# Attention output projection accumulated directly in row layout, with the transposed buffer and its transpose jobs removed

A Trainium2 kernel in raw Bass, reviewed for correctness before it was run.

## The reference

~~~python
import numpy as np
import jax
import jax.numpy as jnp
def _softmax(x, axis=-1):
    return jax.nn.softmax(x, axis=axis)
def _gelu(x):
    return jax.nn.gelu(x, approximate=True)
def _silu(x):
    return jax.nn.silu(x)
def _sigmoid(x):
    return jax.nn.sigmoid(x)
def _layernorm(x, axis=-1, eps=1e-05):
    m = jnp.mean(x, axis=axis, keepdims=True)
    v = jnp.var(x, axis=axis, keepdims=True)
    return (x - m) / jnp.sqrt(v + eps)
def _scatter_add(tgt, idx, src, axis=0):
    return tgt.at[idx].add(src)
def _segment_sum(src, seg, n):
    return jax.ops.segment_sum(src, seg, n)
kernel_name = 'mk_flamingo_gated_d1_seqx_r4_baa6c3'
def setup_inputs(seed: int=0):
    np.random.seed(seed)
    _w = jnp.asarray
    def _rec_inputs():
        import jax
        import jax.numpy as jnp
        _rk = jax.random.key(seed)
        x = -0.0002928 + 1 * jax.random.normal(jax.random.fold_in(_rk, 1), (64, 128, 256), jnp.float32)
        _lenS = 128 - jax.random.randint(jax.random.fold_in(_rk, 7), (64,), 0, max(1, 128 // 4) + 1, jnp.int32)
        _lenS2 = 128 - jax.random.randint(jax.random.fold_in(_rk, 8), (64,), 0, max(1, 128 // 4) + 1, jnp.int32)
        _ctx_1024P = jax.random.normal(jax.random.fold_in(_rk, 11), (64, 16, 256), jnp.float32)
        _ctx_1024c = jax.random.dirichlet(jax.random.fold_in(_rk, 511), 0.3 * jnp.ones((16,), jnp.float32), (64, 128))
        _ctx_1024t = jnp.einsum('bsk,bkd->bsd', _ctx_1024c, _ctx_1024P)
        _ctx_1024t = _ctx_1024t * jax.lax.rsqrt(jnp.mean(jnp.square(_ctx_1024t)) + 1e-12) * 0.953939
        ctx_1024 = -1.39393e-06 + 0.999914 * (_ctx_1024t + 0.3 * jax.random.normal(jax.random.fold_in(_rk, 611), (64, 128, 256), jnp.float32))
        _validS = jnp.arange(128)[None, :] < _lenS[:, None]
        _validS2 = jnp.arange(128)[None, :] < _lenS2[:, None]
        _causal = jnp.tril(jnp.ones((128, 128), dtype=bool))
        mask_BxS2_bf0 = jnp.logical_not(jnp.ones((64, 128), dtype=bool))
        _g = jax.random.normal(jax.random.fold_in(_rk, 9001), (2, 1), jnp.float32)
        _g = jnp.sign(_g) * jnp.maximum(jnp.abs(_g), 1.0) + (_g == 0) * 1.0
        g_xattn = _g[0]
        g_ffn = _g[1]
        return (x, ctx_1024, mask_BxS2_bf0, g_xattn, g_ffn)
    x, ctx_1024, mask_BxS2_bf0, g_xattn, g_ffn = _rec_inputs()
    def _L0_xattn_setup():
        import jax, jax.numpy as jnp
        import numpy as np
        DIM = 256
        HEADS = 16
        DIM_HEAD = 64
        INNER = HEADS * DIM_HEAD
        B, N = (2, 512)
        SCALE = DIM_HEAD ** (-0.5)
        key = jax.random.key(seed)
        ks = jax.random.split(key, 9)
        s_in = 1.0 / np.sqrt(DIM)
        s_inner = 1.0 / np.sqrt(INNER)
        return {'q': jax.random.normal(ks[0], (B, N, DIM), jnp.float32), 'k': jax.random.normal(ks[1], (B, N, DIM), jnp.float32), 'v': jax.random.normal(ks[2], (B, N, DIM), jnp.float32), 'Wq': jax.random.normal(ks[3], (DIM, INNER), jnp.float32) * s_in, 'Wk': jax.random.normal(ks[4], (DIM, INNER), jnp.float32) * s_in, 'Wv': jax.random.normal(ks[5], (DIM, INNER), jnp.float32) * s_in, 'Wo': jax.random.normal(ks[6], (INNER, DIM), jnp.float32) * s_inner, 'bo': jax.random.normal(ks[7], (DIM,), jnp.float32) * s_inner, 'mask': jnp.zeros((B, N), dtype=bool)}
    _L0_xattn_all = _L0_xattn_setup()
    _L0_xattn_in = {k: v for k, v in _L0_xattn_all.items() if k in ('Wq', 'Wk', 'Wv', 'Wo', 'bo')}
    del _L0_xattn_all
    def _L0_ffn_setup():
        import jax, jax.numpy as jnp
        import numpy as np
        BLOCK = 32
        W_BITS = 4
        ACT_BITS = 16
        def act_qdq(x):
            qmax = 2.0 ** (ACT_BITS - 1) - 1.0
            scale = jnp.maximum(jnp.max(jnp.abs(x)) / qmax, 1e-12)
            return jnp.clip(jnp.round(x / scale), -qmax - 1.0, qmax) * scale
        def fixed_qdq_u16(x):
            scale = 1.0 / 65536.0
            return jnp.clip(jnp.round(x / scale), 0.0, 65535.0) * scale
        def lpbq_dequant(w):
            O, I = w.shape
            qmax = 2.0 ** (W_BITS - 1) - 1.0
            wb = w.reshape(O, I // BLOCK, BLOCK)
            s = jnp.maximum(jnp.max(jnp.abs(wb), axis=-1, keepdims=True) / qmax, 1e-12)
            wq = jnp.clip(jnp.round(wb / s), -qmax - 1.0, qmax) * s
            return wq.reshape(O, I)
        key = jax.random.key(seed)
        k1, k2, k3, k4 = jax.random.split(key, 4)
        B, S, H, I = (2, 1024, 256, 768)
        x = jax.random.normal(k1, (B, S, H), jnp.float32)
        w_gate = jax.random.normal(k2, (I, H), jnp.float32) * 0.02
        w_up = jax.random.normal(k3, (I, H), jnp.float32) * 0.02
        w_down = jax.random.normal(k4, (H, I), jnp.float32) * 0.02
        return {'x': x, 'w_gate': w_gate, 'w_up': w_up, 'w_down': w_down}
    _L0_ffn_all = _L0_ffn_setup()
    _L0_ffn_in = {k: v for k, v in _L0_ffn_all.items() if k in ('w_gate', 'w_up', 'w_down')}
    del _L0_ffn_all
    return {'x': x, 'ctx_1024': ctx_1024, 'mask_BxS2_bf0': mask_BxS2_bf0, 'g_xattn': g_xattn, 'g_ffn': g_ffn, 'L0_xattn_Wq': _L0_xattn_in['Wq'], 'L0_xattn_Wk': _L0_xattn_in['Wk'], 'L0_xattn_Wv': _L0_xattn_in['Wv'], 'L0_xattn_Wo': _L0_xattn_in['Wo'], 'L0_xattn_bo': _L0_xattn_in['bo'], 'L0_ffn_w_gate': _L0_ffn_in['w_gate'], 'L0_ffn_w_up': _L0_ffn_in['w_up'], 'L0_ffn_w_down': _L0_ffn_in['w_down']}
def reference(x, ctx_1024, mask_BxS2_bf0, g_xattn, g_ffn, L0_xattn_Wq, L0_xattn_Wk, L0_xattn_Wv, L0_xattn_Wo, L0_xattn_bo, L0_ffn_w_gate, L0_ffn_w_up, L0_ffn_w_down):
    import jax
    import jax.numpy as jnp
    def _L0_xattn_ref(q, k, v, Wq, Wk, Wv, Wo, bo, mask):
        import jax, jax.numpy as jnp
        import numpy as np
        DIM = 256
        HEADS = 16
        DIM_HEAD = 64
        INNER = HEADS * DIM_HEAD
        B, N = (2, 512)
        SCALE = DIM_HEAD ** (-0.5)
        b, n, _ = q.shape
        h, d = (HEADS, DIM_HEAD)
        def split_heads(x):
            return x.reshape(b, n, h, d).transpose(0, 2, 1, 3)
        qh = split_heads(q @ Wq)
        kh = split_heads(k @ Wk)
        vh = split_heads(v @ Wv)
        dots = jnp.einsum('bhid,bhjd->bhij', qh, kh) * SCALE
        mask_value = -jnp.finfo(dots.dtype).max
        dots = jnp.where(mask[:, None, None, :], mask_value, dots)
        causal = jnp.triu(jnp.ones((n, n), dtype=bool), k=1)
        dots = jnp.where(causal[None, None, :, :], mask_value, dots)
        attn = jax.nn.softmax(dots, axis=-1)
        out = jnp.einsum('bhij,bhjd->bhid', attn, vh)
        out = out.transpose(0, 2, 1, 3).reshape(b, n, h * d)
        return out @ Wo + bo
    def _L0_ffn_ref(x, w_gate, w_up, w_down):
        import jax, jax.numpy as jnp
        import numpy as np
        BLOCK = 32
        W_BITS = 4
        ACT_BITS = 16
        def act_qdq(x):
            qmax = 2.0 ** (ACT_BITS - 1) - 1.0
            scale = jnp.maximum(jnp.max(jnp.abs(x)) / qmax, 1e-12)
            return jnp.clip(jnp.round(x / scale), -qmax - 1.0, qmax) * scale
        def fixed_qdq_u16(x):
            scale = 1.0 / 65536.0
            return jnp.clip(jnp.round(x / scale), 0.0, 65535.0) * scale
        def lpbq_dequant(w):
            O, I = w.shape
            qmax = 2.0 ** (W_BITS - 1) - 1.0
            wb = w.reshape(O, I // BLOCK, BLOCK)
            s = jnp.maximum(jnp.max(jnp.abs(wb), axis=-1, keepdims=True) / qmax, 1e-12)
            wq = jnp.clip(jnp.round(wb / s), -qmax - 1.0, qmax) * s
            return wq.reshape(O, I)
        x = act_qdq(x)
        up = act_qdq(x @ lpbq_dequant(w_up).T)
        gate = act_qdq(x @ lpbq_dequant(w_gate).T)
        sig = fixed_qdq_u16(jax.nn.sigmoid(gate))
        gate = act_qdq(gate * sig)
        o = act_qdq(gate * up)
        return o @ lpbq_dequant(w_down).T
    x = x + jnp.tanh(g_xattn[0]) * _L0_xattn_ref(_layernorm(x, axis=-1), ctx_1024, ctx_1024, L0_xattn_Wq, L0_xattn_Wk, L0_xattn_Wv, L0_xattn_Wo, L0_xattn_bo, mask_BxS2_bf0)
    x = x + jnp.tanh(g_ffn[0]) * _L0_ffn_ref(_layernorm(x, axis=-1), L0_ffn_w_gate, L0_ffn_w_up, L0_ffn_w_down)
    return x
_drawn_inputs = setup_inputs
def setup_inputs(seed=0):
    import zlib
    import numpy as np
    out = dict(_drawn_inputs(seed))
    spreads = {}
    factors = {}
    for name, (base, spread) in spreads.items():
        noise = np.random.default_rng([zlib.crc32(name.encode()), seed]).standard_normal(out[name].shape)
        drawn = base * np.exp(spread * noise) if base else spread * noise
        out[name] = jnp.asarray(drawn.astype(out[name].dtype))
    for name, factor in factors.items():
        out[name] = (out[name] * factor).astype(out[name].dtype)
    return out
~~~

## The kernel before

This version passed the check below.

Parts that the change does not touch are left out, as marked.

~~~python
from contextlib import ExitStack
import concourse.bass as bass
from concourse import mybir
ALU = mybir.AluOpType
ACT = mybir.ActivationFunctionType
F32 = mybir.dt.float32
F32R = mybir.dt.float32r
I16 = mybir.dt.int16
U16 = mybir.dt.uint16
U8 = mybir.dt.uint8
X = mybir.AxisListType.X
ABSMAX = bass.bass_isa.ReduceOp.absmax
P = 128
NB = 4
HD = 64
SCALE = HD ** -0.5
FMAX = 3.4028234663852886e38
EPS = 1e-5
QMAX = 32767.0
TINY = 1e-12
WBLOCK = 32
WQMAX = 7.0
def split(hi, lo):
    return [(hi, hi), (lo, hi), (hi, lo)]
def wait(eng, s, n):
    if not isinstance(n, int) or n > 0:
        eng.wait_ge(s, n)
def attention(nc, x, ctx, mask, g_xattn, wq, wk, wv, wo, bo, w_ffn, ident, x1_d, xn2_d, w_raw, amax_x):
    B, S, D = x.shape
    INNER = wq.shape[1]
    assert S == P and D == 2 * P and INNER % P == 0 and B % NB == 0
    KC = D // P
    NC = INNER // P
    G = B // NB
    U = G * NC
    T = NB * P
    VH = 512
    assert NC == 8 and INNER == 2 * VH
    YC = 3
    jobs = []
    for c in range(NC):
        jobs += [(c, "q", 0)]
        if c == NC - 1:
            jobs += [(c, "t", n) for n in range(KC)]
        jobs += [(c, "k", 0)]
        if c < 2:
            jobs += [(c, "v", 2 * c), (c, "v", 2 * c + 1)]
        elif c < 6:
            jobs += [(c, "v", NB + c - 2)]
        if c == YC:
            jobs += [(c, "y", 0), (c, "y", 1)]
    jobs += [(NC - 1, "t", n) for n in range(KC, 2 * KC)]
    NJ = len(jobs)
    FIRST = 2 * KC
    y_at = jobs.index((YC, "y", 0))
    last_k = jobs.index((NC - 1, "k", 0))
    assert NJ % 2 == 0 and FIRST % 2 == 0 and y_at % 2 == 0
    def first_job(n):
        return NJ - FIRST + n
    def jobs_of(c, kind):
        return [(i, n) for i, (cc, k, n) in enumerate(jobs) if cc == c and k == kind]
    def nth(g, i):
        if isinstance(g, int) and g == G:
            return i % 2, NJ // 2 * G - 1
        skipped = 0 if isinstance(g, int) and (g < 0 or (g == 0 and i < y_at)) else 1
        if isinstance(g, int) and g == G - 1 and i == last_k:
            skipped += KC // 2
        return i % 2, (FIRST + i) // 2 + (NJ // 2) * g - skipped
    with ExitStack() as st:
        def sb(name, shape, dt=F32):
            return st.enter_context(nc.sbuf_tensor(name, shape, dt))
        def sem(name):
            return st.enter_context(nc.semaphore(name))
# ... lines 74 to 86 left out
        probT = sb("probT", [P, 2, NB, P])
        neg_max = sb("neg_max", [P, 2, NB])
        psums = sb("psums", [P, 2, NB])
        rsums = sb("rsums", [P, 2, NB])
        o_hi = sb("o_hi", [P, T], F32R)
        o_lo = sb("o_lo", [P, T], F32R)
        yT_sb = sb("yT_sb", [P, KC, T])
        mask_u8 = sb("mask_u8", [P, NB, P], U8)
        mask_add = sb("mask_add", [P, NB, P])
        causal = sb("causal", [P, P])
        x1 = sb("x1", [P, NB, D])
        xn2 = sb("xn2", [P, NB, D])
        bo_g = sb("bo_g", [P, D])
# ... lines 100 to 108 left out
        rstd2 = sb("rstd2", [P, NB])
        mhalf = sb("mhalf", [P, NB])
        proj = [st.enter_context(nc.psum_tensor(f"proj{b}", [P, T], F32)) for b in range(2)]
        score = [st.enter_context(nc.psum_tensor(f"score{h}", [P, NB, P], F32)) for h in range(2)]
        trans = st.enter_context(nc.psum_tensor("trans", [P, NB, P], F32))
        pv = st.enter_context(nc.psum_tensor("pv", [P, NB, P], F32))
        yT = [st.enter_context(nc.psum_tensor(f"yT{n}", [P, T], F32)) for n in range(KC)]
        w_loaded = [sem(f"w{n}_loaded") for n in "qkvo"]
        w_high = sem("w_high")
        w_ready = sem("w_ready")
        small_loaded = sem("small_loaded")
        x_loaded = sem("x_loaded")
        ctx_loaded = sem("ctx_loaded")
# ... lines 122 to 140 left out
        normed = sem("normed")
        transposed = sem("transposed")
        probT_copied = [sem(f"probT_copied{h}") for h in range(2)]
        pv_done = sem("pv_done")
        out_high = sem("out_high")
        out_split = sem("out_split")
        yT_copied = sem("yT_copied")
        wo_done = sem("wo_done")
        stats2_done = sem("stats2_done")
        var2_ready = sem("var2_ready")
        rstd2_ready = sem("rstd2_ready")
        xn2_ready = sem("xn2_ready")
        x1_stored = sem("x1_stored")
        xn2_stored = sem("xn2_stored")
        W1 = w_raw.shape[1] // 3
        NBLK = W1 // WBLOCK
# ... lines 157 to 159 left out
        w_inv = sb("w_inv", [P, NBLK])
        ffn_loaded = sem("ffn_loaded")
        dequantised = sem("dequantised")
        def wait_x1(eng, g):
            if isinstance(g, int) and g == 0:
                return
            for i, n in jobs_of(YC, "y"):
                b, before = nth(g, i)
                eng.wait_ge(copied[b], before + 1)
        def drive(eng, step):
            for c in range(NC):
                step(0, c)
            with eng.Fori(1, G - 1) as i:
                for c in range(NC):
                    step(i, c)
# ... lines 175 to 187 left out
        def _(sp):
# ... lines 189 to 192 left out
            def load_mask(g):
                rows = mask[bass.ds(g * NB, NB)].rearrange("(o b) k -> o b k", o=1)
                sp.dma_start(mask_u8[:], rows.broadcast_to([P, NB, P])).then_inc(mask_loaded, 16)
            def load_w(n):
                w = (wq, wk, wv, wo)[n]
# ... lines 198 to 202 left out
            load_w(1)
            sp.dma_start(tg[:], g_xattn.rearrange("(o n) -> o n", o=1).broadcast_to([P, 1])).then_inc(small_loaded, 16)
            sp.dma_start(bo_g[:], bo.rearrange("(o n) -> o n", o=1).broadcast_to([P, D])).then_inc(small_loaded, 16)
            load_mask(0)
# ... lines 207 to 209 left out
            def store(g):
                wait_x1(sp, g + 1)
                sp.dma_start(x1_d[:, g], x1[:]).then_inc(x1_stored, 16)
                sp.wait_ge(xn2_ready, NB * (g + 1))
                sp.dma_start(xn2_d[:, g], xn2[:]).then_inc(xn2_stored, 16)
            def load_next(g):
                sp.wait_ge(mask_ready, g + 1)
                sp.wait_ge(projected[1], nth(g, 1)[1])
                load_ctx(g + 1)
                load_mask(g + 1)
# ... lines 220 to 235 left out
        def _(gp):
            gp.memset(ident[:], 0.0).then_inc(ident_zero, 1)
            gp.memset(causal[:], 0.0).then_inc(ident_zero, 1)
            gp.wait_ge(ident_zero, 2)
# ... lines 240 to 251 left out
            def step(g, c):
# ... lines 253 to 259 left out
                if c == YC and new:
                    gp.wait_ge(x_loaded, 16 * (g + 1))
                    wait_x1(gp, g)
                    gp.tensor_tensor(xres[:], x_in[:], bo_g[:].rearrange("p (o n) -> p o n", o=1).broadcast_to([P, NB, D]),
                                     ALU.add).then_inc(xres_ready, 1)
                if c == YC + 1 and new and not (isinstance(g, int) and g == 0):
                    make_rstd2(g - 1)
# ... lines 267 to 269 left out
            gp.wait_ge(gate_ready, 1)
            gp.tensor_scalar(bo_g[:], bo_g[:], tg[:, 0:1], None, ALU.mult).then_inc(bo_ready, 1)
            gp.wait_ge(bo_ready, 1)
            drive(gp, step)
            make_rstd2(G - 1)
        @block.scalar
        def _(act):
            def w_high_part(n):
                act.wait_ge(w_loaded[n], 16)
                nc.scalar.activation(w_hi[n][:], w_stage(n), ACT.Copy).then_inc(w_high, 1)
            def high(g, i, n):
                b, before = nth(g, i)
                act.wait_ge(projected[b], before + 1)
                nc.scalar.activation(t_hi[n // KC][:, n % KC, :], proj[b][:], ACT.Copy).then_inc(high_done, 1)
            def exps(u, c, h):
                wait(act, transposed, 2 * (u - 2) + h + 1)
# ... lines 286 to 291 left out
            def step(g, c):
                u, new, soft, old, more = parts(g, c)
                if new:
                    (i, _), = jobs_of(c, "q")
                    b, before = nth(g, i)
                    act.wait_ge(projected[b], before + 1)
                    wait(act, scored, 2 * u)
                    nc.scalar.activation(qT[:], proj[b][:], ACT.Copy, scale=SCALE).then_inc(copied[b], 1)
                nxt = c == NC - 1 and new and more
                ts = jobs_of(c, "t")
                if nxt:
                    for i, n in ts[:KC]:
                        high(g, i, n)
                if old:
                    act.wait_ge(transposed, 2 * (u - 2) + 1)
                    wait(act, pv_done, u - 2)
                    nc.scalar.activation(probT[:, 0], trans[:], ACT.Copy).then_inc(probT_copied[0], 1)
                if c == 2 and not (isinstance(g, int) and g == 0):
                    copy_y(g - 1)
                if soft:
                    exps(u - 1, c + 1, 0)
                if new:
                    (i, _), = jobs_of(c, "k")
                    b, before = nth(g, i)
                    act.wait_ge(projected[b], before + 1)
                    wait(act, scored, 2 * u)
                    nc.scalar.activation(kT[:], proj[b][:], ACT.Copy).then_inc(copied[b], 1)
                if nxt:
                    high(g, *ts[KC])
                if soft:
                    exps(u - 1, c + 1, 1)
                if nxt:
                    high(g, *ts[KC + 1])
                if old:
                    act.wait_ge(pv_done, u - 1)
                    wait(act, wo_done, u - 2)
                    nc.scalar.activation(o_hi[:], pv[:], ACT.Copy).then_inc(out_high, 1)
            def copy_y(g):
                act.wait_ge(wo_done, NC * (g + 1))
                wait_x1(act, g)
                for k in range(KC):
                    nc.scalar.activation(yT_sb[:, k, :], yT[k][:], ACT.Copy).then_inc(yT_copied, 1)
            w_high_part(0)
            w_high_part(1)
            for n in range(2 * KC):
                high(-1, first_job(n), n)
            w_high_part(2)
            act.wait_ge(small_loaded, 32)
            nc.scalar.activation(tg[:], tg[:], ACT.Tanh).then_inc(gate_ready, 1)
            w_high_part(3)
            drive(act, step)
        @block.vector
        def _(dve):
# ... lines 345 to 347 left out
            MOMENTS = NB + 6
            def moments(stats, mean, var_eps, done, n, ready):
                v = nc.vector
                dve.wait_ge(done, n)
                v.tensor_tensor(m_sum[:], stats[:, :, 1], stats[:, :, 4], ALU.add).then_inc(done, 1)
                v.tensor_tensor(m_dif[:], stats[:, :, 1], stats[:, :, 4], ALU.subtract).then_inc(done, 1)
                v.tensor_tensor(v_sum[:], stats[:, :, 2], stats[:, :, 5], ALU.add).then_inc(done, 1)
                dve.wait_ge(done, n + 3)
                v.tensor_scalar(mean[:], m_sum[:], 0.5, None, ALU.mult).then_inc(done, 1)
                v.tensor_tensor(m_sq[:], m_dif[:], m_dif[:], ALU.mult).then_inc(done, 1)
                v.tensor_scalar(v_eps[:], v_sum[:], 1.0 / D, EPS, ALU.mult, ALU.add).then_inc(done, 1)
                dve.wait_ge(done, n + 6)
                v.scalar_tensor_tensor(var_eps[:], m_sq[:], 0.25, v_eps[:], ALU.mult, ALU.add).then_inc(ready, 1)
            def layernorm_stats(g):
                dve.wait_ge(x_loaded, 16 * (g + 1))
# ... lines 363 to 372 left out
            def low(g, i, n, high_before):
                b, before = nth(g, i)
                dve.wait_ge(high_done, high_before + 1)
                nc.vector.tensor_tensor(t_lo[n // KC][:, n % KC, :], proj[b][:], t_hi[n // KC][:, n % KC, :].bitcast(F32),
                                        ALU.subtract).then_inc(copied[b], 1)
            def step(g, c):
                u, new, soft, old, more = parts(g, c)
                nxt = c == NC - 1 and new and more
                if soft:
                    for h in range(2):
                        n = 2 * (u - 1) + h + 1
                        dve.wait_ge(scored, n)
                        wait(dve, exp_done, NB * (n - 2))
                        nc.vector.tensor_tensor(masked[:, h], score[h][:], mask_add[:], ALU.add).then_inc(masked_done, 1)
                        dve.wait_ge(masked_done, n)
                        nc.vector.tensor_reduce(neg_max[:, h, :], masked[:, h], X, ALU.max, negate=True).then_inc(max_done, 1)
                        if nxt:
                            low(g, *jobs_of(c, "t")[h], 2 * KC * (g + 1) + h)
# ... lines 391 to 402 left out
                if new:
                    for i, n in jobs_of(c, "v"):
                        b, before = nth(g, i)
                        dve.wait_ge(projected[b], before + 1)
                        cols = slice((n // NB) * VH, (n // NB + 1) * VH)
                        nc.vector.tensor_copy(v_sb[:, n % NB, cols], proj[b][:]).then_inc(copied[b], 1)
                if nxt:
                    low(g, *jobs_of(c, "t")[KC], 2 * KC * (g + 1) + KC)
                if c == 6 and new and more:
                    layernorm_moments(g + 1)
                ys = c == YC and new and not (isinstance(g, int) and g == 0)
                if ys:
                    residual(g, 0)
                if soft:
                    for h in range(2):
                        n = 2 * (u - 1) + h + 1
                        dve.wait_ge(exp_done, NB * n)
                        wait(dve, normed, n - 2)
                        nc.vector.reciprocal(rsums[:, h, :], psums[:, h, :]).then_inc(recip_done, 1)
                if nxt:
                    low(g, *jobs_of(c, "t")[KC + 1], 2 * KC * (g + 1) + KC + 1)
                if old:
                    dve.wait_ge(out_high, u - 1)
                    wait(dve, wo_done, u - 2)
                    nc.vector.tensor_tensor(o_lo[:], pv[:].rearrange("p b q -> p (b q)"), o_hi[:].bitcast(F32), ALU.subtract).then_inc(out_split, 1)
                if isinstance(g, int):
                    for work, n in beside.get((g, c), []):
                        work(n)
                if ys:
                    residual(g, 1)
                if c == YC + 1 and new and not (isinstance(g, int) and g == 0):
                    second_stats(g - 1)
                if c == 5 and new and more:
                    layernorm_stats(g + 1)
                if c == 6 and new and more:
                    normalise(g + 1)
# ... lines 439 to 447 left out
            def weight_scales(n):
                dve.wait_ge(ffn_loaded, 48)
                wait(dve, dequantised, 5 * n)
                nc.vector.tensor_reduce(w_max[:], blocks(n), X, ALU.max, apply_absolute_value=True).then_inc(dequantised, 1)
                dve.wait_ge(dequantised, 5 * n + 1)
                nc.vector.tensor_scalar(w_scale[:], w_max[:], 1.0 / WQMAX, TINY, ALU.mult, ALU.max).then_inc(dequantised, 1)
# ... lines 454 to 462 left out
                      (0, 6): [(weight_values, 0)],
                      (G - 1, 0): [(weight_scales, 1), (weight_ints, 1)],
                      (G - 1, 1): [(weight_values, 1)],
                      (G - 1, 2): [(weight_scales, 2)],
                      (G - 1, 5): [(weight_ints, 2)],
                      (G, 2): [(weight_values, 2)]}
            def residual(g, n):
                dve.wait_ge(xres_ready, g)
                wait(dve, x1_stored, 16 * (g - 1))
                i, _ = jobs_of(YC, "y")[n]
                b, before = nth(g, i)
                dve.wait_ge(projected[b], before + 1)
                rows = slice(n * NB // 2, (n + 1) * NB // 2)
                nc.vector.scalar_tensor_tensor(x1[:, rows], proj[b][:].rearrange("p (b d) -> p b d", d=D), tg[:, 0:1],
                                               xres[:, rows], ALU.mult, ALU.add).then_inc(copied[b], 1)
            def second_stats(g):
                wait_x1(dve, g + 1)
                for b in range(NB):
                    nc.vector.bn_stats(stats2[:, b, :], x1[:, b, :]).then_inc(stats2_done, 1)
                moments(stats2, mean2, vare2, stats2_done, MOMENTS * g + NB, var2_ready)
            def second_norm(g):
# ... lines 484 to 496 left out
            w_low_part(1)
            for n in range(2 * KC):
                low(-1, first_job(n), n, n)
            w_low_part(2)
            w_low_part(3)
            drive(dve, step)
            residual(G, 0)
            residual(G, 1)
            second_stats(G - 1)
            second_norm(G - 1)
            second_max(G - 1)
        @block.tensor
        def _(pe):
            pe.wait_ge(consts, 1)
            def product(b, before, stat, mov, n=KC):
                wait(pe, copied[b], before)
                passes = [(k, s, m) for k in range(n) for s, m in split(0, 1)]
                for j, (k, s, m) in enumerate(passes):
                    last = nc.tensor.matmul(proj[b][:], stat(s, k), mov(m, k), start=(j == 0), stop=(j == len(passes) - 1))
                last.then_inc(projected[b], 1)
            def weights_left(g, c, i, n):
                b, before = nth(g, i)
# ... lines 519 to 526 left out
            def transpose_in(g, i, n):
# ... lines 528 to 530 left out
                if n == KC:
                    pe.wait_ge(ctx_loaded, 16 * (g + 2))
                wait(pe, copied[b], before)
                src = (xn, ctx_in)[n // KC]
                for e in range(NB):
                    last = nc.tensor.transpose(proj[b][:, e * P:(e + 1) * P], src[:, e, (n % KC) * P:(n % KC + 1) * P], ident[:])
                last.then_inc(projected[b], 1)
            def transpose_prob(u, c, h):
                pe.wait_ge(normed, 2 * u + h + 1)
# ... lines 540 to 552 left out
            def scores(g, c, u):
                for kind in "qk":
                    (i, _), = jobs_of(c, kind)
                    b, before = nth(g, i)
                    pe.wait_ge(copied[b], before + 1)
                for h in range(2):
                    wait(pe, masked_done, 2 * (u - 1) + h + 1)
# ... lines 560 to 563 left out
                                                start=True, stop=True)
                        if b == NB - 1:
                            last.then_inc(scored, 1)
            def out_product(u, c):
                pe.wait_ge(out_split, u + 1)
                w, o = (w_hi[3], w_lo[3]), (o_hi, o_lo)
                for k in range(KC):
                    for j, (s, m) in enumerate(split(0, 1)):
                        at = c * D + k * P
                        last = nc.tensor.matmul(yT[k][:], w[s][:, at:at + P], o[m][:], start=(c == 0 and j == 0),
                                                stop=(c == NC - 1 and j == 2), skip_group_check=True)
                last.then_inc(wo_done, 1)
            def transpose_y(g, i, n):
                b, before = nth(g, i)
                pe.wait_ge(yT_copied, KC * g)
                wait(pe, copied[b], before)
                for e in range(2):
                    for k in range(KC):
                        last = nc.tensor.transpose(proj[b][:, (e * KC + k) * P:(e * KC + k + 1) * P],
                                                   yT_sb[:, k, (2 * n + e) * P:(2 * n + e + 1) * P], ident[:])
                last.then_inc(projected[b], 1)
            def step(g, c):
                u, new, soft, old, more = parts(g, c)
                co = (c - 2) % NC
                nxt = c == NC - 1 and new and more
                ts = jobs_of(c, "t")
                first = isinstance(g, int) and g == 0 and c == 0
# ... lines 591 to 595 left out
                if nxt:
                    transpose_in(g, *ts[0])
                if oldest and c != NC - 2:
                    if isinstance(g, int) and u == 3:
                        pe.wait_ge(w_ready, 4)
                    if c == 3:
                        wait(pe, yT_copied, KC * g)
                    out_product(u - 3, (c - 3) % NC)
                if nxt:
                    transpose_in(g, *ts[1])
                if old:
                    transpose_prob(u - 2, co, 0)
                if first:
# ... lines 609 to 616 left out
                    out_product(u - 3, (c - 3) % NC)
                if first:
                    pe.wait_ge(w_ready, 3)
                if new:
                    for i, n in jobs_of(c, "v"):
                        value(g, i, n)
                ys = jobs_of(c, "y") if new and not (isinstance(g, int) and g == 0) else []
                if nxt:
                    transpose_in(g, *ts[3])
                if ys:
                    transpose_y(g, *ys[0])
                if old:
                    times_v(u - 2, co)
                if ys:
                    transpose_y(g, *ys[1])
                if new:
                    scores(g, c, u)
            for n in range(2 * KC):
                transpose_in(-1, first_job(n), n)
            drive(pe, step)
            for i, n in jobs_of(YC, "y"):
                transpose_y(G, i, n)
def two_buffers(eng, G, step):
    step(0, 0, False)
    step(1, 1, False)
    with eng.Fori(1, G // 2 - 1) as i:
        step(2 * i, 0, False)
        step(2 * i + 1, 1, False)
    step(G - 2, 0, False)
    step(G - 1, 1, True)
def skip_two(eng, G, step):
    step(2, 0, False)
    step(3, 1, False)
# ... lines 650 to 659 left out
def gate_products(nc, w_raw, ident, xn2_d, n_x_d, gate_d, wup, wd, n_x, xT, stage, amax_x, ext_gate, s_x, G):
    I, KC = wup[0].shape[2], wup[0].shape[1]
    D = KC * P
    IC, T = I // P, NB * P
    RING = IC
    W1 = IC * D
    with ExitStack() as st:
        def sb(name, shape, dt=F32):
            return st.enter_context(nc.sbuf_tensor(name, shape, dt))
        def sem(name):
            return st.enter_context(nc.semaphore(name))
# ... lines 671 to 675 left out
        ring = [st.enter_context(nc.psum_tensor(f"ring{n}", [P, T], F32)) for n in range(RING)]
        tr = [st.enter_context(nc.psum_tensor(f"tr{k}", [P, T], F32)) for k in range(KC)]
# ... lines 678 to 694 left out
        HI = IC // 2
# ... lines 696 to 703 left out
        def _(sp):
            def load(t, b):
                sp.dma_start(xin[:, b], xn2_d[:, t]).then_inc(x_loaded[b], 16)
            def step(t, b, more):
# ... lines 708 to 711 left out
                sp.wait_ge(x_int, KC * (t + 1))
                sp.dma_start(n_x_d[:, 0] if last else n_x_d[:, 1:][:, t], n_x[:, b]).then_inc(n_x_stored[b], 16)
                if last:
                    return
# ... lines 716 to 732 left out
        def _(act):
            for n in range(len(w_jobs)):
                act.wait_ge(w_transposed, n + 1)
                to, bank = weights(n, 0)
                nc.scalar.activation(to, bank, ACT.Copy).then_inc(w_high, 1)
            def quantise_x(t, b):
                wait(act, n_x_stored[b], 8 * (t - b))
                wait(act, x_ready, KC * (t - 1))
                for k in range(KC):
                    act.wait_ge(x_transposed, KC * t + k + 1)
                    nc.scalar.activation(n_x[:, b, k, :], tr[k][:], ACT.Copy, scale=inv_x[:, 0:1]).then_inc(x_int, 1)
                wait(act, product_done, IC * (t - 1))
                for k in range(KC):
                    act.wait_ge(x_int, KC * t + k + 1)
                    nc.scalar.activation(xT[b][0][:, k, :], n_x[:, b, k, :], ACT.Copy).then_inc(x_high, 1)
            def step(t, b, last):
                if not last:
                    quantise_x(t + 1, 1 - b)
                for n in range(IC):
                    act.wait_ge(product_done, IC * t + n + 1)
                    if n == 0:
                        wait(act, reduced, 4 * (t - 1))
                        wait(act, stored[b], 8 * (t - b))
                    nc.scalar.activation(stage[b][:, n * T:(n + 1) * T], ring[n][:], ACT.Copy).then_inc(staged, 1)
            act.wait_ge(scale_step, 2)
            quantise_x(0, 0)
# ... lines 759 to 819 left out
NEGATIVE_SILU = 0.279
def gate_scales(nc, gate_d, last_gate, ext_gate, s_x, s_g, k_g, k_p, s_p, G, N):
    with ExitStack() as st:
        def sb(name, shape, dt=F32):
            return st.enter_context(nc.sbuf_tensor(name, shape, dt))
        def sem(name):
            return st.enter_context(nc.semaphore(name))
# ... lines 827 to 843 left out
        with ExitStack() as st1:
# ... lines 845 to 854 left out
            def _(dve):
# ... lines 856 to 861 left out
                v.tensor_reduce(a1[:, 0:1], ext_gate[:, 0, :], X, ALU.max).then_inc(local, 1)
                v.tensor_reduce(a1[:, 1:2], ext_gate[:, 1, :], X, ALU.min, negate=True).then_inc(local, 1)
                dve.wait_ge(overall, 1)
                chain(v.tensor_tensor(a3[:], a2[:, 0:1], a2[:, 1:2], ALU.max))
# ... lines 866 to 876 left out
        with ExitStack() as st2:
            gate = st2.enter_context(nc.sbuf_tensor("gate_all", [P, N], F32))
            n_g = st2.enter_context(nc.sbuf_tensor("n_g_all", [P, N], I16))
            sig = st2.enter_context(nc.sbuf_tensor("sig_all", [P, N], F32))
            n_s = st2.enter_context(nc.sbuf_tensor("n_s_all", [P, N], U16))
            prod = st2.enter_context(nc.sbuf_tensor("prod_all", [P, N], F32))
            amax = st2.enter_context(nc.sbuf_tensor("amax_prod", [P, G], F32))
            am1 = st2.enter_context(nc.sbuf_tensor("am1", [P, 1], F32))
            loaded, rounded, sig_done, sig_int, prod_done, reduced, am_local, am_all = (
                st2.enter_context(nc.semaphore(n)) for n in
                ("gate_all_loaded", "gate_all_rounded", "sig_all_done", "sig_all_int", "prod_all_done", "prod_reduced", "am_local", "am_all"))
            block = st2.enter_context(nc.Block())
            def if_slow(eng):
                return eng.If(eng.value_load(slow[0:1, 0:1], min_val=0, max_val=1) == 1)
            @block.sync
# ... lines 892 to 906 left out
            def _(act):
                act.wait_ge(slow_known, 1)
                with if_slow(act):
                    with act.Fori(0, G) as t:
                        act.wait_ge(loaded, 16 * t + 16)
                        nc.scalar.activation(n_g[:], gate[:], ACT.Copy, scale=k_g[:, 0:1]).then_inc(rounded, 1)
                        act.wait_ge(rounded, t + 1)
                        nc.scalar.activation(sig[:], n_g[:], ACT.Sigmoid, scale=s_g[:, 0:1]).then_inc(sig_done, 1)
            @block.vector
            def _(dve):
                v = nc.vector
                dve.wait_ge(slow_known, 1)
                with if_slow(dve):
                    v.memset(prod[:], 0.0).then_inc(prod_done, 1)
                    with dve.Fori(0, G) as t:
# ... lines 922 to 925 left out
                        dve.wait_ge(prod_done, t + 2)
                        v.tensor_reduce(amax[:, bass.ds(t, 1)], prod[:], X, ALU.max, apply_absolute_value=True).then_inc(reduced, 1)
                    dve.wait_ge(reduced, G)
                    v.tensor_reduce(am1[:], amax[:], X, ALU.max).then_inc(am_local, 1)
# ... lines 930 to 939 left out
PAIRS = 3
def up_product(nc, pe, pair, wup, xT, reads, done):
    KC, T = wup[0].shape[1], NB * P
# ... lines 943 to 949 left out
class Ahead:
    def __init__(self, nc, st):
        self.loaded = [st.enter_context(nc.semaphore(f"x_ahead_loaded{b}")) for b in range(2)]
        self.widened, self.high, self.ready = (st.enter_context(nc.semaphore(f"x_ahead_{n}")) for n in ("widened", "high", "ready"))
def up_products(nc, n_x_d, gate_d, wup, n_x, xT, x_wide, gate, sig, stage, n_p, ahead, amax_up, s_g, k_g, k_p, G, IC):
    T = NB * P
    KC = wup[0].shape[1]
    H = IC * T // 2
    PN = 2 * T
    assert IC == 2 * PAIRS
    with ExitStack() as st:
        def sb(name, shape, dt=F32):
            return st.enter_context(nc.sbuf_tensor(name, shape, dt))
        def sem(name):
            return st.enter_context(nc.semaphore(name))
        n_g = sb("n_g2", [P, 2, H], I16)
        n_s = sb("n_s2", [P, 2, H], U16)
        pair = [st.enter_context(nc.psum_tensor(f"pair{n}", [P, PN], F32)) for n in range(PAIRS)]
# ... lines 968 to 1018 left out
        def _(act):
            def high(t, b):
                act.wait_ge(x_loaded[b], 8 * t + 8 * b)
                wait(act, x_ready, KC * (t - 1))
                nc.scalar.activation(x_wide[:], n_x[:, 1 - b], ACT.Copy).then_inc(x_widened, 1)
                wait(act, product_done, PAIRS * (t - 1))
                for k in range(KC):
                    nc.scalar.activation(xT[1 - b][0][:, k, :], n_x[:, 1 - b, k, :], ACT.Copy).then_inc(x_high, 1)
            def round_gate(t, h):
                wait(act, gate_loaded[h], 16 * t)
                wait(act, silu_int[h], t)
                nc.scalar.activation(n_g[:, h], gate[:, h], ACT.Copy, scale=k_g[:, 0:1]).then_inc(rounded[h], 1)
            def sigmoid(t, h):
                act.wait_ge(rounded[h], t + 1)
                wait(act, sig_int[h], t)
                nc.scalar.activation(sig[:, h], n_g[:, h], ACT.Sigmoid, scale=s_g[:, 0:1]).then_inc(sig_done[h], 1)
            def step(t, b, last):
# ... lines 1036 to 1040 left out
                else:
                    act.wait_ge(ahead.loaded[0], 16)
                    act.wait_ge(x_ready, KC * (G - 1))
                    nc.scalar.activation(x_wide[:], n_x[:, 1], ACT.Copy).then_inc(ahead.widened, 1)
                    act.wait_ge(product_done, PAIRS * (G - 1))
                    for k in range(KC):
                        nc.scalar.activation(xT[1][0][:, k, :], n_x[:, 1, k, :], ACT.Copy).then_inc(ahead.high, 1)
                if kept(t):
                    for i in range(PAIRS):
                        act.wait_ge(product_done, PAIRS * t + i + 1)
                        nc.scalar.activation(stage[b][:, i * PN:(i + 1) * PN], pair[i][:], ACT.Copy).then_inc(staged, 1)
            two_buffers(act, G, step)
        @block.vector
        def _(dve):
# ... lines 1055 to 1062 left out
            def maximum(t, b, i):
# ... lines 1064 to 1066 left out
                else:
                    dve.wait_ge(product_done, PAIRS * t + i + 1)
                    up = pair[i][:]
                v.tensor_reduce(amax_up[:, bass.ds(PAIRS * t + i, 1)], up, X, ALU.max, apply_absolute_value=True).then_inc(reduced, 1)
            def step(t, b, last):
                silu(t, 0)
# ... lines 1073 to 1083 left out
def hidden_max(nc, n_x_d, n_u_d, wup, n_x, xT, x_wide, up, n_u, hid, n_p, ahead, prefetch, amax_up, amax_hid, s_x, s_p, s_hid, G, N):
    KC, T = wup[0].shape[1], NB * P
    PN = 2 * T
    x_loaded, x_widened, x_high, x_ready = ahead.loaded, ahead.widened, ahead.high, ahead.ready
    with ExitStack() as st:
        def sb(name, shape, dt=F32):
            return st.enter_context(nc.sbuf_tensor(name, shape, dt))
        def sem(name):
            return st.enter_context(nc.semaphore(name))
# ... lines 1093 to 1098 left out
        pair = [st.enter_context(nc.psum_tensor(f"pair4{n}", [P, PN], F32)) for n in range(PAIRS)]
# ... lines 1100 to 1147 left out
        def _(act):
            def high(t, b):
                act.wait_ge(x_loaded[b], 8 * (t - b))
                wait(act, x_ready, KC * (t - 2))
                nc.scalar.activation(x_wide[:], n_x[:, 1 - b], ACT.Copy).then_inc(x_widened, 1)
                wait(act, product_done, PAIRS * (t - 3))
                for k in range(KC):
                    nc.scalar.activation(xT[1 - b][0][:, k, :], n_x[:, 1 - b, k, :], ACT.Copy).then_inc(x_high, 1)
            def step(t, b, last):
                wait(act, stored[b], 8 * (t - b))
                wait(act, hid_done, PAIRS * (t - 1))
                for i in range(PAIRS):
# ... lines 1160 to 1162 left out
                    else:
                        act.wait_ge(product_done, PAIRS * (t - 2) + i + 1)
                        source = pair[i][:]
                    nc.scalar.activation(n_u[:, b, part], source, ACT.Copy, scale=k_u[:, 0:1]).then_inc(up_int, 1)
                if not (isinstance(t, int) and (t == 0 or t >= G - 2)):
                    high(t + 2, b)
# ... lines 1169 to 1214 left out
def down_loads(nc, st, n_u_d, x1_d, n_u, x1, G):
    n_u_loaded = [st.enter_context(nc.semaphore(f"n_u_loaded{b}")) for b in range(2)]
    x1_loaded = [st.enter_context(nc.semaphore(f"x1_loaded{b}")) for b in range(2)]
# ... lines 1218 to 1222 left out
def down_products(nc, loads, g_ffn, ident, n_h, yT_sb, res, n_p, wd, out, amax_hid, s_hid, G, IC):
    D = wd[0].shape[1] // IC
    KC, T = D // P, NB * P
    HJ = IC // 2
    H = HJ * T
    n_u, x1, n_u_loaded, x1_loaded, load, load_x1 = loads
    with ExitStack() as st:
        def sb(name, shape, dt=F32):
            return st.enter_context(nc.sbuf_tensor(name, shape, dt))
        def sem(name):
            return st.enter_context(nc.semaphore(name))
# ... lines 1234 to 1243 left out
        yT = [[st.enter_context(nc.psum_tensor(f"yT5{b}{k}", [P, T], F32)) for k in range(KC)] for b in range(2)]
        y = [st.enter_context(nc.psum_tensor(f"y5{b}", [P, NB, D], F32)) for b in range(2)]
# ... lines 1246 to 1386 left out
def program(nc, x, ctx, mask, g_xattn, g_ffn, wq, wk, wv, wo, bo, w_gate, w_up, w_down, out):
    B, S, D = x.shape
    I = w_up.shape[0]
    G, IC, KC, T = B // NB, I // P, D // P, NB * P
    N = IC * T
    assert G % 2 == 0 and G >= 8
    def dram(name, shape, dt=F32):
        return nc.dram_tensor(name, shape, dt, kind="Internal").ap()
# ... lines 1395 to 1399 left out
    with ExitStack() as st:
        def sb(name, shape, dt=F32):
            return st.enter_context(nc.sbuf_tensor(name, shape, dt))
# ... lines 1403 to 1412 left out
        with ExitStack() as st1:
            def sb1(name, shape, dt=F32, side="left"):
                return st1.enter_context(nc.sbuf_tensor(name, shape, dt, side=side))
# ... lines 1416 to 1420 left out
            n_p = st.enter_context(nc.sbuf_tensor("n_p", [P, G, N], I16, side="right"))
# ... lines 1422 to 1441 left out
INPUTS = ["x", "ctx_1024", "mask_BxS2_bf0", "g_xattn", "g_ffn", "L0_xattn_Wq", "L0_xattn_Wk", "L0_xattn_Wv", "L0_xattn_Wo",
          "L0_xattn_bo", "L0_ffn_w_gate", "L0_ffn_w_up", "L0_ffn_w_down"]
def kernel(**inputs):
# ... lines 1445 to 1449 left out
    for name in INPUTS:
        a = np.ascontiguousarray(inputs[name])
        arrays[f"in_{name}"] = a
        args.append(nc.dram_tensor(f"in_{name}", a.shape, mybir.dt.from_np(a.dtype), kind="ExternalInput").ap())
    out = nc.dram_tensor("out_x", inputs["x"].shape, F32, kind="ExternalOutput").ap()
# ... lines 1455 to 1458 left out
~~~

## The change

The output projection used to accumulate y transposed in PSUM. ScalarE copied it to SBUF, and TensorE transposed it back through the shared `proj` buffers before the residual. The new version swaps the operands: `o` becomes stationary and `w_o` moving, so each batch's y accumulates in PSUM in the layout the residual needs. VectorE then reads `y` straight from PSUM. This removes `yT_sb`, `copy_y`, `transpose_y` and the two "y" jobs per group, simplifies `nth`, and signals completion through a new semaphore `x1_ready`.

~~~diff
--- before.py
+++ after.py
@@ -46,26 +46,19 @@
         if c < 2:
             jobs += [(c, "v", 2 * c), (c, "v", 2 * c + 1)]
         elif c < 6:
             jobs += [(c, "v", NB + c - 2)]
-        if c == YC:
-            jobs += [(c, "y", 0), (c, "y", 1)]
     jobs += [(NC - 1, "t", n) for n in range(KC, 2 * KC)]
     NJ = len(jobs)
     FIRST = 2 * KC
-    y_at = jobs.index((YC, "y", 0))
     last_k = jobs.index((NC - 1, "k", 0))
-    assert NJ % 2 == 0 and FIRST % 2 == 0 and y_at % 2 == 0
+    assert NJ % 2 == 0 and FIRST % 2 == 0
     def first_job(n):
         return NJ - FIRST + n
     def jobs_of(c, kind):
         return [(i, n) for i, (cc, k, n) in enumerate(jobs) if cc == c and k == kind]
     def nth(g, i):
-        if isinstance(g, int) and g == G:
-            return i % 2, NJ // 2 * G - 1
-        skipped = 0 if isinstance(g, int) and (g < 0 or (g == 0 and i < y_at)) else 1
-        if isinstance(g, int) and g == G - 1 and i == last_k:
-            skipped += KC // 2
+        skipped = KC // 2 if isinstance(g, int) and g == G - 1 and i == last_k else 0
         return i % 2, (FIRST + i) // 2 + (NJ // 2) * g - skipped
     with ExitStack() as st:
         def sb(name, shape, dt=F32):
             return st.enter_context(nc.sbuf_tensor(name, shape, dt))
@@ -89,9 +82,8 @@
         psums = sb("psums", [P, 2, NB])
         rsums = sb("rsums", [P, 2, NB])
         o_hi = sb("o_hi", [P, T], F32R)
         o_lo = sb("o_lo", [P, T], F32R)
-        yT_sb = sb("yT_sb", [P, KC, T])
         mask_u8 = sb("mask_u8", [P, NB, P], U8)
         mask_add = sb("mask_add", [P, NB, P])
         causal = sb("causal", [P, P])
         x1 = sb("x1", [P, NB, D])
@@ -111,9 +103,9 @@
         proj = [st.enter_context(nc.psum_tensor(f"proj{b}", [P, T], F32)) for b in range(2)]
         score = [st.enter_context(nc.psum_tensor(f"score{h}", [P, NB, P], F32)) for h in range(2)]
         trans = st.enter_context(nc.psum_tensor("trans", [P, NB, P], F32))
         pv = st.enter_context(nc.psum_tensor("pv", [P, NB, P], F32))
-        yT = [st.enter_context(nc.psum_tensor(f"yT{n}", [P, T], F32)) for n in range(KC)]
+        y = st.enter_context(nc.psum_tensor("y", [P, NB, D], F32))
         w_loaded = [sem(f"w{n}_loaded") for n in "qkvo"]
         w_high = sem("w_high")
         w_ready = sem("w_ready")
         small_loaded = sem("small_loaded")
@@ -143,9 +135,9 @@
         probT_copied = [sem(f"probT_copied{h}") for h in range(2)]
         pv_done = sem("pv_done")
         out_high = sem("out_high")
         out_split = sem("out_split")
-        yT_copied = sem("yT_copied")
+        x1_ready = sem("x1_ready")
         wo_done = sem("wo_done")
         stats2_done = sem("stats2_done")
         var2_ready = sem("var2_ready")
         rstd2_ready = sem("rstd2_ready")
@@ -162,11 +154,9 @@
         dequantised = sem("dequantised")
         def wait_x1(eng, g):
             if isinstance(g, int) and g == 0:
                 return
-            for i, n in jobs_of(YC, "y"):
-                b, before = nth(g, i)
-                eng.wait_ge(copied[b], before + 1)
+            eng.wait_ge(x1_ready, 2 * g)
         def drive(eng, step):
             for c in range(NC):
                 step(0, c)
             with eng.Fori(1, G - 1) as i:
@@ -305,10 +295,8 @@
                 if old:
                     act.wait_ge(transposed, 2 * (u - 2) + 1)
                     wait(act, pv_done, u - 2)
                     nc.scalar.activation(probT[:, 0], trans[:], ACT.Copy).then_inc(probT_copied[0], 1)
-                if c == 2 and not (isinstance(g, int) and g == 0):
-                    copy_y(g - 1)
                 if soft:
                     exps(u - 1, c + 1, 0)
                 if new:
                     (i, _), = jobs_of(c, "k")
@@ -325,13 +313,8 @@
                 if old:
                     act.wait_ge(pv_done, u - 1)
                     wait(act, wo_done, u - 2)
                     nc.scalar.activation(o_hi[:], pv[:], ACT.Copy).then_inc(out_high, 1)
-            def copy_y(g):
-                act.wait_ge(wo_done, NC * (g + 1))
-                wait_x1(act, g)
-                for k in range(KC):
-                    nc.scalar.activation(yT_sb[:, k, :], yT[k][:], ACT.Copy).then_inc(yT_copied, 1)
             w_high_part(0)
             w_high_part(1)
             for n in range(2 * KC):
                 high(-1, first_job(n), n)
@@ -409,11 +392,10 @@
                 if nxt:
                     low(g, *jobs_of(c, "t")[KC], 2 * KC * (g + 1) + KC)
                 if c == 6 and new and more:
                     layernorm_moments(g + 1)
-                ys = c == YC and new and not (isinstance(g, int) and g == 0)
-                if ys:
-                    residual(g, 0)
+                if c == 2 and not (isinstance(g, int) and g == 0):
+                    residual(g)
                 if soft:
                     for h in range(2):
                         n = 2 * (u - 1) + h + 1
                         dve.wait_ge(exp_done, NB * n)
@@ -427,10 +409,8 @@
                     nc.vector.tensor_tensor(o_lo[:], pv[:].rearrange("p b q -> p (b q)"), o_hi[:].bitcast(F32), ALU.subtract).then_inc(out_split, 1)
                 if isinstance(g, int):
                     for work, n in beside.get((g, c), []):
                         work(n)
-                if ys:
-                    residual(g, 1)
                 if c == YC + 1 and new and not (isinstance(g, int) and g == 0):
                     second_stats(g - 1)
                 if c == 5 and new and more:
                     layernorm_stats(g + 1)
@@ -465,17 +445,16 @@
                       (G - 1, 1): [(weight_values, 1)],
                       (G - 1, 2): [(weight_scales, 2)],
                       (G - 1, 5): [(weight_ints, 2)],
                       (G, 2): [(weight_values, 2)]}
-            def residual(g, n):
+            def residual(g):
                 dve.wait_ge(xres_ready, g)
                 wait(dve, x1_stored, 16 * (g - 1))
-                i, _ = jobs_of(YC, "y")[n]
-                b, before = nth(g, i)
-                dve.wait_ge(projected[b], before + 1)
-                rows = slice(n * NB // 2, (n + 1) * NB // 2)
-                nc.vector.scalar_tensor_tensor(x1[:, rows], proj[b][:].rearrange("p (b d) -> p b d", d=D), tg[:, 0:1],
-                                               xres[:, rows], ALU.mult, ALU.add).then_inc(copied[b], 1)
+                dve.wait_ge(wo_done, NC * g)
+                for n in range(2):
+                    rows = slice(n * NB // 2, (n + 1) * NB // 2)
+                    nc.vector.scalar_tensor_tensor(x1[:, rows], y[:, rows], tg[:, 0:1],
+                                                   xres[:, rows], ALU.mult, ALU.add).then_inc(x1_ready, 1)
             def second_stats(g):
                 wait_x1(dve, g + 1)
                 for b in range(NB):
                     nc.vector.bn_stats(stats2[:, b, :], x1[:, b, :]).then_inc(stats2_done, 1)
@@ -499,10 +478,8 @@
                 low(-1, first_job(n), n, n)
             w_low_part(2)
             w_low_part(3)
             drive(dve, step)
-            residual(G, 0)
-            residual(G, 1)
             second_stats(G - 1)
             second_norm(G - 1)
             second_max(G - 1)
         @block.tensor
@@ -566,23 +543,13 @@
                             last.then_inc(scored, 1)
             def out_product(u, c):
                 pe.wait_ge(out_split, u + 1)
                 w, o = (w_hi[3], w_lo[3]), (o_hi, o_lo)
-                for k in range(KC):
+                for e in range(NB):
                     for j, (s, m) in enumerate(split(0, 1)):
-                        at = c * D + k * P
-                        last = nc.tensor.matmul(yT[k][:], w[s][:, at:at + P], o[m][:], start=(c == 0 and j == 0),
-                                                stop=(c == NC - 1 and j == 2), skip_group_check=True)
+                        last = nc.tensor.matmul(y[:, e, :], o[s][:, e * P:(e + 1) * P], w[m][:, c * D:(c + 1) * D],
+                                                start=(c == 0 and j == 0), stop=(c == NC - 1 and j == 2), skip_group_check=True)
                 last.then_inc(wo_done, 1)
-            def transpose_y(g, i, n):
-                b, before = nth(g, i)
-                pe.wait_ge(yT_copied, KC * g)
-                wait(pe, copied[b], before)
-                for e in range(2):
-                    for k in range(KC):
-                        last = nc.tensor.transpose(proj[b][:, (e * KC + k) * P:(e * KC + k + 1) * P],
-                                                   yT_sb[:, k, (2 * n + e) * P:(2 * n + e + 1) * P], ident[:])
-                last.then_inc(projected[b], 1)
             def step(g, c):
                 u, new, soft, old, more = parts(g, c)
                 co = (c - 2) % NC
                 nxt = c == NC - 1 and new and more
@@ -598,9 +565,9 @@
                 if oldest and c != NC - 2:
                     if isinstance(g, int) and u == 3:
                         pe.wait_ge(w_ready, 4)
                     if c == 3:
-                        wait(pe, yT_copied, KC * g)
+                        wait_x1(pe, g)
                     out_product(u - 3, (c - 3) % NC)
                 if nxt:
                     transpose_in(g, *ts[1])
                 if old:
@@ -619,24 +586,17 @@
                     pe.wait_ge(w_ready, 3)
                 if new:
                     for i, n in jobs_of(c, "v"):
                         value(g, i, n)
-                ys = jobs_of(c, "y") if new and not (isinstance(g, int) and g == 0) else []
                 if nxt:
                     transpose_in(g, *ts[3])
-                if ys:
-                    transpose_y(g, *ys[0])
                 if old:
                     times_v(u - 2, co)
-                if ys:
-                    transpose_y(g, *ys[1])
                 if new:
                     scores(g, c, u)
             for n in range(2 * KC):
                 transpose_in(-1, first_job(n), n)
             drive(pe, step)
-            for i, n in jobs_of(YC, "y"):
-                transpose_y(G, i, n)
 def two_buffers(eng, G, step):
     step(0, 0, False)
     step(1, 1, False)
     with eng.Fori(1, G // 2 - 1) as i:
~~~

## The check

The check is the build for the chip, then a run in the instruction-level simulator with its race detector on. The run must end, and the outputs must be finite and agree with the reference within bounds. The ways it can end:

A. it passes
B. a data race: two accesses to the same memory (SBUF, PSUM or DRAM) that nothing orders, a PSUM bank conflict among them
C. a semaphore race: a wait that different increments can meet, or an increment or clear that is not ordered with a wait and can change what the wait sees
D. deadlock or hang: instructions wait on each other for ever, whether the build finds the cycle, the simulator stops, or the run times out
E. NaN or inf turns up in an output or on the way
F. wrong values: finite, but they differ from the reference by more than the check allows
G. a read of memory that was never written or still holds another tile's data, or an access out of bounds
H. the build refuses the kernel: no space, an operand or instruction that the hardware rules do not allow, or a check of the builder such as low-precision accumulation
I. the chip stops the program with an error

## The review, before the run

**PSUM accumulation in `out_product` (least trust).**
- `y` is `[P, NB, D]` fp32, which is 4 x 256 x 4 B = 4 KiB per partition, or two 2 KiB banks. Slices e=0,1 share one bank and e=2,3 share the other.
- The old `yT[k]` was `[P, T]`, a whole bank per accumulation group.
- The new loop runs `for e in range(NB)` with `start=(c == 0 and j == 0)`, so every e issues its own start at c=0. The Trainium skill's PSUM page says a start clears the written bits of the whole 2 KiB bank on the quadrants it writes, not only of its own columns.

Trace of the first bank:
- c=0, e=0: start, then two accumulating passes. Columns 0-255 hold the c=0 sum and their bits are set.
- c=0, e=1: the start clears the bits of all 512 columns, then sets only 256-511. The data of e=0 survives, but its bits are clear.
- c=1, e=0, j=0: no start and clear bits, so this matmul overwrites the c=0 sum. From j=1 on it accumulates again.
- e=1 is complete, because no start follows it.

The second bank behaves the same way, so e=2 loses c=0 and e=3 is right. In every group, batches 0 and 2 of 4 lose the chunk of heads 0 and 1, which is 128 of 1024 inner columns.

The result is finite. With unit-scale values and weights scaled by 1/sqrt(1024), the missing term is up to about sqrt(1/8) = 0.35 on early causal rows. It is then multiplied by tanh(g) with |g| >= 1, so at least 0.76. That is far above rounding error, and it also feeds the second layernorm and the FFN. `skip_group_check=True` keeps the group check from objecting. No later line restores the lost sum.

**Order on `y`.**
- VectorE reads after `dve.wait_ge(wo_done, NC * g)`. Unit 8g-1 finishes in PE step (g,2), giving exactly 8g increments.
- PE restarts y in step (g,3) after `wait_x1(pe, g)`, which is x1_ready >= 2g. There is no data race or bank conflict on y.

**`x1_ready` counts.** `residual` runs once for each g=1..G and adds 2 each time, 32 in total. `store(G-1)` needs 2G = 32. The old `copy_y` had to run at (G,2), so `drive` reaches that step and the last residual happens.

**Deadlock.** In step (g,2) VectorE's v copy already needs PE past `out_product`. PE's wait in (g,3) needs only the VectorE work of (g,2). No cycle found.

**`xres`, `x1`.**
- GpSimd rewrites `xres` after `wait_x1(gp, g)`.
- `residual(g)` waits `xres_ready >= g` and `x1_stored >= 16(g-1)`, which covers the stores up to group g-2. Safe.

**Job numbering.**
- NJ = 8 q + 8 k + 8 v + 4 t = 28, which is even.
- `nth(-1, 24+n)` gives n//2 and `nth(0,0)` gives 2.
- Each group adds 14 per buffer.
- In group G-1 the absent t0 and t1 fall one in each buffer before the last k at index 25, so subtracting 1 is right.
- `load_next` waits for 2+14g on buffer 1.

**Operands.** `o[s][:, e*P:(e+1)*P]` is [inner, query] and `w[m][:, c*D:(c+1)*D]` is [inner, d], so the output is [query, d] and matches `x1`. The three hi/lo passes are kept. Each 256-column output stays inside one bank. The residual has one PSUM tensor input.

**Space.** proj 2 + score 2 + trans 1 + pv 1 + y 2 = 8 banks, as before. SBUF shrinks.

**Uninitialised reads.** c=0 writes every column of y before any read, so no NaN is expected.

Chances: A 6%, B 2%, C 1%, D 1%, E 0.5%, F 87%, G 0.5%, H 1.5%, I 0.5%.

Forecast: F.

## The result

The version gave wrong values.

~~~text
output 0 (64, 128, 256): relative error 1.011e-01 (under 2e-2 is asked for); farthest at (4, 0, 153): -0.10499235987663269 for 1.1316509246826172
~~~

## The repair

A later version passed the same check. Against the failing version:

~~~diff
--- before.py
+++ after.py
@@ -541,19 +541,19 @@
                                                 start=True, stop=True)
                         if b == NB - 1:
                             last.then_inc(scored, 1)
             def out_product(u, c):
                 pe.wait_ge(out_split, u + 1)
                 w, o = (w_hi[3], w_lo[3]), (o_hi, o_lo)
                 for e in range(NB):
                     for j, (s, m) in enumerate(split(0, 1)):
                         last = nc.tensor.matmul(y[:, e, :], o[s][:, e * P:(e + 1) * P], w[m][:, c * D:(c + 1) * D],
-                                                start=(c == 0 and j == 0), stop=(c == NC - 1 and j == 2), skip_group_check=True)
+                                                start=(c == 0 and j == 0 and e % 2 == 0), stop=(c == NC - 1 and j == 2), skip_group_check=True)
                 last.then_inc(wo_done, 1)
             def step(g, c):
                 u, new, soft, old, more = parts(g, c)
                 co = (c - 2) % NC
                 nxt = c == NC - 1 and new and more
                 ts = jobs_of(c, "t")
                 first = isinstance(g, int) and g == 0 and c == 0
                 oldest = not isinstance(g, int) or 3 <= u < U + 3
                 if first:
~~~

## Why

**The fault.** `y` is declared `[P, NB, D]` in fp32. One batch slice `y[:, e, :]` is 256 x 4 B = 1 KiB per partition, so two slices share each 2 KiB bank: e = 0 with 1, and e = 2 with 3. The loop in `out_product` gives every slice its own start flag:

`start=(c == 0 and j == 0)`

The Trainium skill's page "PSUM — Partial Sum Buffer" states that a starting matmul clears the written bits over the whole bank, on the quadrants it writes, and leaves the data alone. A later matmul without the flag adds where the bit is set and overwrites where it is clear.

**The order of events in one bank.** PE issues the slices in loop order within each call.
- c = 0, e = 0: start, then two adding passes. Columns 0-255 hold the c = 0 product and their bits are set.
- c = 0, e = 1: this start clears the bits of all 512 columns, then sets only columns 256-511. The sum of e = 0 is still there, with its bits clear.
- c = 1, e = 0, j = 0: no start and clear bits, so the c = 0 sum is overwritten. The bits are now set, and everything from here on is added.
- The e = 1 sum is whole, because no start follows it in that bank.

So e = 0 ends as the sum over c = 1..7 instead of 0..7. The second bank does the same to e = 2. Each loses one of eight inner chunks, which is two of sixteen heads.

The same flag expression was right in the older code. There each `yT[k]` was `[P, T]`, 512 fp32 or one whole bank, so no second group lived under the cleared region.

**The message.** The farthest element is (4, 0, 153). With NB = 4, batch 4 is group 1, slice e = 0, one of the slices that lose a chunk. Row 0 can attend only to key 0, so its value vectors are not averaged down and the missing term tends to be larger there than in later rows. The two printed values differ by about 1.24. The result is finite because every column was written before it was read.

**The repair.** One condition is added: `and e % 2 == 0`. Only e = 0 and e = 2 now start. At c = 0, e = 1, j = 0 the bits of columns 256-511 are clear from the start of e = 0, so that matmul overwrites whatever data was there and sets the bits. From then on both slices add. The columns are disjoint, and the starting slice comes first in program order. This is one of the two idioms the same page gives for two groups in one bank, so it is a cure and does not merely silence the check.

It changes nothing else. The new `nth` numbering, `x1_ready`, the wait in front of c = 3 and the swapped operands stand unaltered in the version that passed.

**Not settled.** The message gives one element, so that all e = 0 and e = 2 slices were wrong, and all e = 1 and e = 3 slices right, is derived and not shown. How the relative error of 1.011e-01 is formed is not printed either, so that figure is not reproduced here.

## On a chip

Yes, it would do harm on a chip: batches 0 and 2 of every four would lose the first chunk of the projection and no error would be raised. This rests on the skill's PSUM page, which reports the bank-wide clearing as measured on trn2 and says that only a comparison with a reference catches it.

## The review in hindsight

The forecast was right. The deciding step was sizing a slice against a bank ("Slices e=0,1 share one bank and e=2,3 share the other") and then following the written bits from c=0 through c=1. The reported element, slice e = 0 of group 1 in row 0, is where that trace put the damage.

There are two small flaws. The review says the missing term is "up to about sqrt(1/8) = 0.35". That figure is a typical size, a standard deviation, and not a bound; the printed output values, which also carry the effect through the second layernorm and the FFN, differ by about 1.24. The direction of the conclusion was not affected.

It also says that `skip_group_check=True` "keeps the group check from objecting". Nothing shown tells what that check would have caught; the flag's name is the only support.

## What to carry to other kernels

When an accumulator changes shape, work out how many bytes one accumulation group takes and how many groups share a 2 KiB PSUM bank. If two groups in the same bank and quadrants are open at once, only the first matmul issued there may carry `start`; later groups on disjoint columns, in the quadrants that first matmul wrote, find their bits clear and overwrite by themselves. A start condition that was right for one group per bank need not carry over; in this loop order the trace gives finite wrong numbers, with no error, in each slice but the last one started in its bank.
